# Group norm, cumulative-softmax gating between two channel projections, residual and ReLU

A Trainium2 kernel in raw Bass, and a series of changes to it. Each change is traced through the code, then its result is given.

Each of the 64 images passes through a software pipeline of slots: slot k does statistics for image k, the first projection for image k - 1, and so on up to the store of image k - 7. Every engine has its own instruction stream, with the first eight slots unrolled, a `Fori` loop over turns of eight, and an unrolled tail. The buffers `xt`, `wt` and `wsq1` are rings of eight, while `units[0]` and `units[1]` serve the first projection and the two spreads and `units[2]` serves the output projection. Softmax work is done for two images at a time, split into three bf16 parts, and restacked by DMA. Counting semaphores order the engines: each wait inside a slot compares against a count computed from the slot number and the stage's lag.

## The reference

~~~python
import numpy as np
import jax
import jax.numpy as jnp
def _softmax(x, axis=-1):
    return jax.nn.softmax(x, axis=axis)
def _gelu(x):
    return jax.nn.gelu(x, approximate=True)
def _silu(x):
    return jax.nn.silu(x)
def _sigmoid(x):
    return jax.nn.sigmoid(x)
def _layernorm(x, axis=-1, eps=1e-5):
    m = jnp.mean(x, axis=axis, keepdims=True)
    v = jnp.var(x, axis=axis, keepdims=True)
    return (x - m) / jnp.sqrt(v + eps)
def _scatter_add(tgt, idx, src, axis=0):
    return tgt.at[idx].add(src)
def _segment_sum(src, seg, n):
    return jax.ops.segment_sum(src, seg, n)
kernel_name = 'mk_conv_preact_d1_conv_nchw128_fff1d3'
def setup_inputs(seed: int = 0):
    np.random.seed(seed)
    _w = jnp.asarray
    def _rec_inputs():
        import jax
        import jax.numpy as jnp
        _gk = jax.random.key(seed)
        x = -0.0003972 + 0.9999 * jax.random.normal(jax.random.fold_in(_gk, 1), (64, 128, 64, 25), jnp.float32)
        return x
    x = _rec_inputs()
    def _L0_conv_setup():
        import jax, jax.numpy as jnp
        import numpy as np
        N_HEAD = 8
        key = jax.random.key(seed)
        ks = jax.random.split(key, 5)
        N, C, T, V = (64, 128, 64, 25)
        x = jax.random.normal(ks[0], (N, C, T, V), dtype=jnp.float32)
        Wa = jax.random.normal(ks[1], (C, C), dtype=jnp.float32) * (1.0 / np.sqrt(C))
        ba = jax.random.normal(ks[2], (C,), dtype=jnp.float32) * 0.01
        Wp = jax.random.normal(ks[3], (C, C), dtype=jnp.float32) * (1.0 / np.sqrt(C))
        bp = jax.random.normal(ks[4], (C,), dtype=jnp.float32) * 0.01
        temp = jnp.ones((N_HEAD, 1), dtype=jnp.float32)
        denom_bias = jnp.zeros((N_HEAD, 1, 1), dtype=jnp.float32)
        return {'x': x, 'Wa': Wa, 'ba': ba, 'Wp': Wp, 'bp': bp, 'temp': temp, 'denom_bias': denom_bias}
    _L0_conv_all = _L0_conv_setup()
    _L0_conv_in = {k: v for k, v in _L0_conv_all.items() if k in ('Wa', 'ba', 'Wp', 'bp', 'temp', 'denom_bias', )}
    del _L0_conv_all
    return {
        "x": x,
        "L0_conv_Wa": _L0_conv_in["Wa"],
        "L0_conv_ba": _L0_conv_in["ba"],
        "L0_conv_Wp": _L0_conv_in["Wp"],
        "L0_conv_bp": _L0_conv_in["bp"],
        "L0_conv_temp": _L0_conv_in["temp"],
        "L0_conv_denom_bias": _L0_conv_in["denom_bias"],
    }
def reference(x, L0_conv_Wa, L0_conv_ba, L0_conv_Wp, L0_conv_bp, L0_conv_temp, L0_conv_denom_bias):
    import jax
    import jax.numpy as jnp
    def _L0_conv_ref(x, Wa, ba, Wp, bp, temp, denom_bias):
        import jax, jax.numpy as jnp
        import numpy as np
        N_HEAD = 8
        N, C, T, V = x.shape
        H = N_HEAD
        hd = C // H
        res = x
        w = jnp.einsum('nctv,oc->notv', x, Wa) + ba[None, :, None, None]
        w = w.reshape(N, H, hd, T, V).transpose(0, 1, 3, 4, 2).reshape(N, H, T * V, hd)
        w_sq = w * w
        denom = jnp.maximum(jnp.cumsum(w_sq, axis=2), 1e-12)
        w_normed = w_sq / denom + denom_bias
        tmp = jnp.sum(w_normed, axis=-1) * temp
        Pi = jax.nn.softmax(tmp, axis=2)
        dots = jnp.cumsum(w_sq * Pi[..., None], axis=2) / (jnp.cumsum(Pi, axis=2) + 1e-08)[..., None]
        attn = 1.0 / (1.0 + dots)
        y = -(w * Pi[..., None]) * attn
        y = y.reshape(N, H, T, V, hd).transpose(0, 1, 4, 2, 3).reshape(N, C, T, V)
        y = jnp.einsum('nctv,oc->notv', y, Wp) + bp[None, :, None, None]
        y = y + res
        return jax.nn.relu(y)
    def _gn(v, G=32, eps=1e-5):
        B_, C_, H_, W_ = v.shape
        g = v.reshape(B_, G, C_ // G, H_, W_)
        m = jnp.mean(g, axis=(2, 3, 4), keepdims=True)
        s = jnp.var(g, axis=(2, 3, 4), keepdims=True)
        return ((g - m) / jnp.sqrt(s + eps)).reshape(v.shape)
    def _ln_c(v, eps=1e-6):
        m = jnp.mean(v, axis=1, keepdims=True)
        s = jnp.var(v, axis=1, keepdims=True)
        return (v - m) / jnp.sqrt(s + eps)
    def _ln_t(v, eps=1e-5):
        m = jnp.mean(v, axis=-1, keepdims=True)
        s = jnp.var(v, axis=-1, keepdims=True)
        return (v - m) / jnp.sqrt(s + eps)
    def _to_tokens(v):
        B_, C_, H_, W_ = v.shape
        return v.reshape(B_, C_, H_ * W_).transpose(0, 2, 1)
    def _from_tokens(t, like):
        B_, C_, H_, W_ = like.shape
        return t.transpose(0, 2, 1).reshape(B_, C_, H_, W_)
    x = x + _L0_conv_ref(_gn(x), L0_conv_Wa, L0_conv_ba, L0_conv_Wp, L0_conv_bp, L0_conv_temp, L0_conv_denom_bias)
    return x
_drawn_inputs = setup_inputs
def setup_inputs(seed=0):
    import zlib
    import numpy as np
    out = dict(_drawn_inputs(seed))
    spreads = {'L0_conv_temp': (1.0, 0.6), 'L0_conv_denom_bias': (0.0, 2.0)}
    factors = {'L0_conv_Wa': 25.622, 'L0_conv_ba': 200.0, 'L0_conv_Wp': 25.876, 'L0_conv_bp': 8.0}
    for name, (base, spread) in spreads.items():
        noise = np.random.default_rng([zlib.crc32(name.encode()), seed]).standard_normal(out[name].shape)
        drawn = base * np.exp(spread * noise) if base else spread * noise
        out[name] = jnp.asarray(drawn.astype(out[name].dtype))
    for name, factor in factors.items():
        out[name] = (out[name] * factor).astype(out[name].dtype)
    return out
~~~

## The kernel

This version passes the check below.

~~~python
import concourse.bass as bass
from concourse import mybir
from contextlib import ExitStack
N, C, T, V = 64, 128, 64, 25
TV = T * V
HEADS, GROUPS = 8, 32
HD = C // HEADS
BATCH, QUARTERS, EIGHTHS, PARTS = 2, 4, 8, 3
Q, EI = TV // QUARTERS, TV // EIGHTHS
HALF = TV // 2
RING = 8
STAT, WIDE, HEAD, SOFT, SCAN, PROJ, STORE = 0, 1, 2, 4, 5, 6, 7
SLOTS = N + STORE
GN_EPS, CUM_EPS, DENOM_MIN = 1e-5, 1e-8, 1e-12
FLOOR = 2.0 ** -64
LN_SCALE = 2.0 ** -32
MATRICES = ["ident", "group4", "mean_spread", "before", "same", "same_eps", "first_eps", "shift"]
BANK = 512
def pieces(lo, hi):
    out = []
    while lo < hi:
        end = min(hi, (lo // BANK + 1) * BANK)
        out.append((lo, end))
        lo = end
    return out
def conv_preact(nc, x, wa_t, wp_t, chan, rows, mats, sel, pick, group32, out):
    f32, bf16 = mybir.dt.float32, mybir.dt.bfloat16
    ALU, ACT, AX = mybir.AluOpType, mybir.ActivationFunctionType, mybir.AxisListType
    x_v = x.rearrange("n c t v -> n c (t v)")
    out_v = out.rearrange("n c t v -> n c (t v)")
    with ExitStack() as ctx:
        def sb(name, shape, dtype=f32):
            return ctx.enter_context(nc.sbuf_tensor(name, shape, dtype))
        def sem(name):
            return ctx.enter_context(nc.semaphore(name))
        xt = [sb(f"x{i}", [C, TV]) for i in range(RING)]
        wt = [sb(f"w{i}", [C, TV]) for i in range(RING)]
        wsq1 = [sb(f"wsq1_{i}", [C, TV]) for i in range(RING)]
        wsq = [sb(f"wsq{i}", [C, TV]) for i in range(2)]
        cum = [sb(f"cum{i}", [C, TV]) for i in range(2)]
        wa_sb, wp_sb = sb("wa", [C, C]), sb("wp", [C, C])
        wa_scaled = [sb(f"wa_scaled{i}", [C, C]) for i in range(2)]
        residual = [sb(f"residual{i}", [C, C]) for i in range(RING)]
        m_sb = sb("mats", [C, len(MATRICES), C])
        mat = {name: m_sb[:, i, :] for i, name in enumerate(MATRICES)}
        sel_f = sb("sel_f", [PARTS * 32, 2 * BATCH, C])
        sel_sb = sb("sel", [PARTS * 32, 2 * BATCH, C], bf16)
        pick_sb = sb("pick", [C, 2 * BATCH, 32])
        headw = sb("headw", [C, 2 * BATCH, 32])
        group_sb = sb("group32", [C, GROUPS])
        chan_sb = sb("chan", [C, 3])
        rows_sb = sb("rows", [C, 2 + EIGHTHS])
        c_row = sb("c_row", [C, 1])
        eps_gn = sb("eps_gn", [C, 1])
        gsum = sb("gsum", [C, RING])
        negm = sb("negm", [C, RING])
        ssq = sb("ssq", [C, RING])
        lvar = sb("lvar", [C, RING])
        rstd = sb("rstd", [C, RING])
        rstd1 = sb("rstd1", [C, RING])
        nmr = sb("nmr", [C, RING])
        bias_w = sb("bias_w", [C, RING])
        bias_o = sb("bias_o", [C, RING])
        E = sb("E", [C, EI])
        Ef = sb("Ef", [C, EI + 1])
        D = sb("D", [C, EI])
        spread_f = sb("spread_f", [C, 2, EI])
        rest = sb("rest", [C, 2, EI])
        parts = sb("parts", [C, PARTS, 2 * EI], bf16)
        stack = [sb(f"stack{i}", [PARTS * 32, QUARTERS, 2 * EI], bf16) for i in range(2)]
        rho, Nr = spread_f[:, 0, :], spread_f[:, 1, :]
        qmax, qmax8, rmax, ebias, esum = (sb("qmax", [C, 1]), sb("qmax8", [C, EIGHTHS]), sb("rmax", [C, 1]),
                                          sb("ebias", [C, 1]), sb("esum", [C, 1]))
        sums = sb("sums", [C, 2])
        nrs = sb("nrs", [C, 1])
        units = [ctx.enter_context(nc.psum_tensor(f"unit{i}", [C, 2 * BANK], f32)) for i in range(3)]
        head_ps = ctx.enter_context(nc.psum_tensor("head_ps", [C, BANK], f32))
        stat_ps = ctx.enter_context(nc.psum_tensor("stat_ps", [C, BANK], f32))
        W_UNITS, O_UNIT, R_UNITS, N_UNITS = (0, 1), 2, (0, 1), (0, 1)
        consts_loaded, setup_dve = sem("consts_loaded"), sem("setup_dve")
        x_loaded = [sem(f"x_loaded{i}") for i in range(RING)]
        stored = [sem(f"stored{i}") for i in range(RING)]
        gsum_ps, gsum_done, mean_ps, negm_done = sem("gsum_ps"), sem("gsum_done"), sem("mean_ps"), sem("negm_done")
        ssq_done, var_ps, lvar_done, rstd_done = sem("ssq_done"), sem("var_ps"), sem("lvar_done"), sem("rstd_done")
        nmr_done, bias_o_done, bias_ps, bias_w_done = (sem("nmr_done"), sem("bias_o_done"), sem("bias_ps"),
                                                       sem("bias_w_done"))
        wa_scaled_done, rstd1_done, residual_done = sem("wa_scaled_done"), sem("rstd1_done"), sem("residual_done")
        w_ps, wsq_done, w_done = sem("w_ps"), sem("wsq_done"), sem("w_done")
        cum_done, clamp_done, lncum_done, rcum_done = (sem("cum_done"), sem("clamp_done"), sem("lncum_done"),
                                                       sem("rcum_done"))
        wsq1_done, ratio_done, head_done = sem("wsq1_done"), sem("ratio_done"), sem("head_done")
        qmax_done, qmax8_done, qmax_ps, rmax_done, ebias_done = (sem("qmax_done"), sem("qmax8_done"), sem("qmax_ps"),
                                                                 sem("rmax_done"), sem("ebias_done"))
        e_done, floor_done, sums_ps, sums_done, d_done = (sem("e_done"), sem("floor_done"), sem("sums_ps"),
                                                          sem("sums_done"), sem("d_done"))
        prev_done, nrs_done, neg_done, re_done, rho_done, q_done, n_done = (sem("prev_done"), sem("nrs_done"), sem("neg_done"), sem("re_done"),
                                                                  sem("rho_done"), sem("q_done"), sem("n_done"))
        hi_done, rest_done, mid_done, lo_done = sem("hi_done"), sem("rest_done"), sem("mid_done"), sem("lo_done")
        stacked = [sem("stacked0"), sem("stacked1")]
        pool_passed, sp_passed = sem("pool_passed"), sem("sp_passed")
        rho_ps, g_done, lng_done, rg_done = sem("rho_ps"), sem("g_done"), sem("lng_done"), sem("rg_done")
        n_ps, wn_done, y_done, o_ps, o_done = sem("n_ps"), sem("wn_done"), sem("y_done"), sem("o_ps"), sem("o_done")
        loads = [(wa_sb, wa_t), (wp_sb, wp_t), (m_sb, mats), (sel_f, sel), (pick_sb, pick), (group_sb, group32),
                 (chan_sb, chan), (rows_sb, rows)]
        SETUP = 16 * len(loads)
        def halves(h):
            return slice(h * HALF, (h + 1) * HALF)
        def run_slots(eng, slot, last_turn=N // RING):
            for k in range(RING):
                slot(k, 0, k, lambda lag, k=k: k - lag >= 0)
            with eng.Fori(1, last_turn) as turn:
                for u in range(RING):
                    slot(turn * RING + u, turn, u, lambda lag: True)
            for k in range(last_turn * RING, SLOTS):
                slot(k, k // RING, k % RING, lambda lag, k=k: k - lag < N)
        def batches(turn, u):
            return turn * (RING // BATCH) + ((u - SOFT) // BATCH + 1)
        def softmax_slot(u, there):
            return u % BATCH == 0 and there(SOFT)
        block = ctx.enter_context(nc.Block())
        @block.sync
        def _(sp):
            for t, src in loads:
                sp.dma_start(t[:], src).then_inc(consts_loaded, 16)
            for n in range(RING):
                sp.dma_start(xt[n][:, :], x_v[n, :, :]).then_inc(x_loaded[n], 16)
            def slot(k, turn, u, there):
                if there(STORE):
                    up = (u - STORE) % RING
                    sp.wait_ge(o_done, 2 * (k - STORE) + 2)
                    if not isinstance(k, int) or k + 1 < N:
                        sp.dma_start(xt[up][:, :], x_v[k + 1, :, :]).then_inc(x_loaded[up], 16)
                    sp.dma_start(out_v[k - STORE, :, :], wt[up][:, :]).then_inc(stored[up], 16)
                if softmax_slot(u, there):
                    b1 = batches(turn, u)
                    at = (u // BATCH) % 2
                    if there(STORE):
                        sp.wait_ge(n_ps, 2 * (k - STORE) + 2)
                        sp.sem_inc(sp_passed, 1)
                    for p, done in enumerate((hi_done, mid_done, lo_done)):
                        sp.wait_ge(done, b1)
                        sp.sem_inc(sp_passed, 1)
                        for j in range(QUARTERS):
                            sp.dma_start(stack[at][32 * p:32 * p + 32, j, :],
                                         parts[32 * j:32 * j + 32, p, :]).then_inc(stacked[at], 16)
            run_slots(sp, slot, N // RING - 1)
            for u in range(RING):
                sp.wait_ge(stored[u], 16 * (N // RING))
        @block.tensor
        def _(pe):
            pe.wait_ge(consts_loaded, SETUP)
            pe.wait_ge(setup_dve, 4)
            def slot(k, turn, u, there):
                softmax = softmax_slot(u, there)
                b1 = batches(turn, u)
                def spread(lag, which, done_sem, unit_of, free):
                    s, at = (u - lag) % BATCH, ((u - lag + SOFT) // BATCH) % 2
                    rows_done = QUARTERS * PARTS * 16
                    pe.wait_ge(stacked[at], rows_done * (turn * (RING // BATCH // 2) + ((u - lag) // BATCH // 2 + 1)))
                    for h in range(2):
                        free(h)
                        for odd in range(2):
                            for j in (2 * h, 2 * h + 1):
                                start = (2 * (j % 2) + odd) * EI
                                for lo, hi in pieces(start, start + EI):
                                    src = which * EI + lo - start
                                    last = nc.tensor.matmul(units[unit_of[h]][:, lo:hi],
                                                            sel_sb[:, odd * BATCH + s, :],
                                                            stack[at][:, j, src:src + hi - lo], start=True,
                                                            stop=True, skip_group_check=True)
                        last.then_inc(done_sem, 1)
                def spread_n():
                    def free(h):
                        pe.wait_ge(g_done, 2 * (k - SCAN) + h + 1)
                    spread(SCAN, 1, n_ps, N_UNITS, free)
                def spread_rho():
                    def free(h):
                        if there(WIDE):
                            pe.wait_ge(w_done, 2 * (k - WIDE) + h + 1)
                        else:
                            pe.wait_ge(wn_done, 2 * (k - SCAN - 1) + h + 1)
                    spread(SCAN, 0, rho_ps, R_UNITS, free)
                def wide(h):
                    if h == 0:
                        pe.wait_ge(wa_scaled_done, k - WIDE + 1)
                    if True:
                        if there(SCAN + 1):
                            pe.wait_ge(wn_done, 2 * (k - SCAN - 1) + h + 1)
                        elif there(HEAD):
                            pe.wait_ge(w_done, 2 * (k - HEAD) + h + 1)
                        for lo, hi in pieces(0, HALF):
                            last = nc.tensor.matmul(units[W_UNITS[h]][:, lo:hi], wa_scaled[(u - WIDE) % 2][:, :],
                                                    xt[(u - WIDE) % RING][:, h * HALF + lo:h * HALF + hi],
                                                    start=True, stop=True)
                        last.then_inc(w_ps, 1)
                def project(h):
                    up = (u - PROJ) % RING
                    if h == 0:
                        pe.wait_ge(residual_done, k - PROJ + 1)
                    if h == 1 or there(PROJ + 1):
                        pe.wait_ge(o_done, 2 * (k - PROJ) + h)
                    cuts = pieces(0, HALF)
                    for lo, hi in cuts:
                        nc.tensor.matmul(units[O_UNIT][:, lo:hi], residual[up][:, :],
                                         xt[up][:, h * HALF + lo:h * HALF + hi], start=True, stop=False)
                    if h == 0:
                        pe.wait_ge(y_done, k - PROJ + 1)
                    for lo, hi in cuts:
                        last = nc.tensor.matmul(units[O_UNIT][:, lo:hi], wp_sb[:, :],
                                                wt[up][:, h * HALF + lo:h * HALF + hi], start=False, stop=True)
                    last.then_inc(o_ps, 1)
                def heads():
                    s = (u - HEAD) % BATCH
                    pe.wait_ge(ratio_done, k - HEAD + 1)
                    if s == 0 and there(SOFT):
                        pe.wait_ge(sums_done, b1)
                        pe.wait_ge(prev_done, b1)
                    for odd in range(2):
                        for j in range(QUARTERS):
                            at = (2 * j + odd) * EI
                            last = nc.tensor.matmul(head_ps[32 * j:32 * j + 32, 0:EI],
                                                    headw[:, odd * BATCH + s, :],
                                                    cum[(u - HEAD) % 2][:, at:at + EI],
                                                    start=(s == 0 and odd == 0), stop=(s == BATCH - 1 and odd == 1),
                                                    skip_group_check=True)
                    last.then_inc(head_done, 1)
                def row_max():
                    pe.wait_ge(qmax8_done, b1)
                    nc.tensor.matmul(head_ps[:, EI:EI + EIGHTHS], mat["same"], qmax8[:, :], start=True, stop=True,
                                     skip_group_check=True).then_inc(qmax_ps, 1)
                def row_sums():
                    pe.wait_ge(floor_done, b1)
                    col = head_ps[:, Q:Q + 1]
                    nc.tensor.matmul(col, mat["before"], esum[:, :], start=True, stop=False, skip_group_check=True)
                    nc.tensor.matmul(col, mat["same_eps"], esum[:, :], start=False, stop=True, skip_group_check=True)
                    nc.tensor.matmul(head_ps[:, Q + 1:Q + 2], mat["same"], esum[:, :], start=True, stop=True,
                                     skip_group_check=True)
                    col = head_ps[:, Q + 2:Q + 3]
                    nc.tensor.matmul(col, mat["shift"], Ef[:, EI:EI + 1], start=True, stop=False,
                                     skip_group_check=True)
                    nc.tensor.matmul(col, mat["first_eps"], esum[:, :], start=False, stop=True,
                                     skip_group_check=True).then_inc(sums_ps, 1)
                def group_sums():
                    pe.wait_ge(x_loaded[u], (turn + 1) * 16)
                    if there(STAT + 1):
                        pe.wait_ge(bias_w_done, k)
                    for j in range(QUARTERS):
                        last = nc.tensor.matmul(stat_ps[32 * j:32 * j + 32, 0:Q], group_sb[:, :],
                                                xt[u][:, j * Q:(j + 1) * Q], start=True, stop=True,
                                                skip_group_check=True)
                    last.then_inc(gsum_ps, 1)
                def group_mean():
                    pe.wait_ge(gsum_done, k + 1)
                    nc.tensor.matmul(stat_ps[:, Q:Q + 1], mat["mean_spread"], gsum[:, u:u + 1], start=True,
                                     stop=True, skip_group_check=True).then_inc(mean_ps, 1)
                def group_var():
                    pe.wait_ge(ssq_done, k + 1)
                    nc.tensor.matmul(stat_ps[:, Q + 1:Q + 2], mat["group4"], ssq[:, u:u + 1], start=True,
                                     stop=True, skip_group_check=True).then_inc(var_ps, 1)
                def bias():
                    pe.wait_ge(nmr_done, k + 1)
                    nc.tensor.matmul(stat_ps[:, Q + 2:Q + 3], wa_sb[:, :], nmr[:, u:u + 1], start=True, stop=True,
                                     skip_group_check=True).then_inc(bias_ps, 1)
                if there(STAT):
                    group_sums()
                if there(WIDE):
                    wide(0)
                if there(STAT):
                    group_mean()
                if there(WIDE):
                    wide(1)
                if softmax:
                    row_max()
                if there(PROJ):
                    project(0)
                if there(SCAN):
                    spread_rho()
                if there(STAT):
                    group_var()
                if there(PROJ):
                    project(1)
                if softmax:
                    row_sums()
                if there(STAT):
                    bias()
                if there(HEAD):
                    heads()
                if there(SCAN):
                    spread_n()
            run_slots(pe, slot)
        @block.scalar
        def _(act):
            act.preload_act_table_set("natural_log_exp_and_others")
            act.wait_ge(setup_dve, 4)
            def slot(k, turn, u, there):
                b1 = batches(turn, u)
                m, um = k - WIDE, (u - WIDE) % RING
                c = cum[(u - WIDE) % 2]
                g = wsq1[(u - SCAN) % RING]
                if there(WIDE):
                    act.wait_ge(bias_w_done, m + 1)
                    if there(WIDE + 2):
                        act.wait_ge(ratio_done, m - 1)
                    if there(WIDE + RING):
                        act.wait_ge(stored[um], 16 * (turn + (u - WIDE) // RING))
                    for h in range(2):
                        act.wait_ge(w_ps, 2 * m + h + 1)
                        ps = units[W_UNITS[h]][:, 0:HALF]
                        act.activation(wsq[um % 2][:, halves(h)], ps, ACT.Square,
                                       bias=bias_w[:, um:um + 1]).then_inc(wsq_done, 1)
                        act.activation(wt[um][:, halves(h)], ps, ACT.Identity,
                                       bias=bias_w[:, um:um + 1]).then_inc(w_done, 1)
                if softmax_slot(u, there):
                    act.wait_ge(ebias_done, b1)
                    act.activation(E[:, :], head_ps[:, 0:EI], ACT.Exp, bias=ebias[:, :],
                                   accum_out=esum[:, :]).then_inc(e_done, 1)
                if there(STAT):
                    act.wait_ge(negm_done, k + 1)
                    act.activation(wsq1[u][:, :], xt[u][:, :], ACT.Square, bias=negm[:, u:u + 1],
                                   accum_out=ssq[:, u:u + 1]).then_inc(ssq_done, 1)
                if there(WIDE):
                    act.wait_ge(clamp_done, m + 1)
                    act.activation(c[:, :], c[:, :], ACT.Ln).then_inc(lncum_done, 1)
                if there(STAT):
                    act.wait_ge(var_ps, k + 1)
                    act.activation(lvar[:, u:u + 1], stat_ps[:, Q + 1:Q + 2], ACT.Ln, bias=eps_gn[:, :],
                                   scale=1.0 / (C // GROUPS * TV)).then_inc(lvar_done, 1)
                    act.wait_ge(lvar_done, k + 1)
                    act.activation(rstd[:, u:u + 1], lvar[:, u:u + 1], ACT.Exp, scale=-0.5).then_inc(rstd_done, 1)
                if there(WIDE):
                    act.wait_ge(lncum_done, m + 1)
                    act.activation(c[:, :], c[:, :], ACT.Exp, scale=-1.0).then_inc(rcum_done, 1)
                if there(SCAN):
                    act.wait_ge(g_done, 2 * (k - SCAN) + 2)
                    act.activation(g[:, :], g[:, :], ACT.Ln, scale=LN_SCALE).then_inc(lng_done, 1)
                    act.wait_ge(lng_done, k - SCAN + 1)
                    act.activation(g[:, :], g[:, :], ACT.Exp, scale=-1.0).then_inc(rg_done, 1)
            run_slots(act, slot)
        @block.gpsimd
        def _(pool):
            pool.wait_ge(consts_loaded, SETUP)
            def slot(k, turn, u, there):
                b1 = batches(turn, u)
                if there(PROJ):
                    um = (u - PROJ) % RING
                    pool.wait_ge(rg_done, k - PROJ + 1)
                    pool.wait_ge(wn_done, 2 * (k - PROJ) + 2)
                    pool.tensor_tensor(wt[um][:, :], wt[um][:, :], wsq1[um][:, :], ALU.mult).then_inc(y_done, 1)
                if there(HEAD):
                    c, q = cum[(u - HEAD) % 2], wsq[(u - HEAD) % 2]
                    pool.wait_ge(rcum_done, k - HEAD + 1)
                    pool.tensor_tensor(c[:, :], c[:, :], q[:, :], ALU.mult).then_inc(ratio_done, 1)
                if there(WIDE):
                    um = (u - WIDE) % RING
                    pool.wait_ge(wsq_done, 2 * (k - WIDE) + 2)
                    pool.sem_inc(pool_passed, 1)
                    pool.tensor_scalar(wsq1[um][:, :], wsq[um % 2][:, :], 1.0, 1.0, ALU.add,
                                       ALU.mult).then_inc(wsq1_done, 1)
                if there(STAT):
                    pool.wait_ge(rstd_done, k + 1)
                    pool.sem_inc(pool_passed, 1)
                    pool.tensor_scalar(wa_scaled[u % 2][:, :], wa_sb[:, :], rstd[:, u:u + 1], 1.0, ALU.mult,
                                       ALU.mult).then_inc(wa_scaled_done, 1)
                    pool.tensor_scalar(rstd1[:, u:u + 1], rstd[:, u:u + 1], 1.0, 1.0, ALU.add,
                                       ALU.mult).then_inc(rstd1_done, 1)
                    pool.wait_ge(rstd1_done, k + 1)
                    pool.sem_inc(pool_passed, 1)
                    pool.tensor_scalar(residual[u][:, :], mat["ident"], rstd1[:, u:u + 1], 1.0, ALU.mult,
                                       ALU.mult).then_inc(residual_done, 1)
                if softmax_slot(u, there):
                    both = spread_f[:, :, :].rearrange("p a b -> p (a b)")
                    left = rest[:, :, :].rearrange("p a b -> p (a b)")
                    pool.wait_ge(hi_done, b1)
                    pool.tensor_tensor(left, both, parts[:, 0, :], ALU.subtract).then_inc(rest_done, 1)
                    pool.wait_ge(mid_done, b1)
                    pool.tensor_tensor(parts[:, 2, :], left, parts[:, 1, :], ALU.subtract).then_inc(lo_done, 1)
            run_slots(pool, slot)
        @block.vector
        def _(dve):
            dve.wait_ge(consts_loaded, SETUP)
            dve.memset(eps_gn[:, :], GN_EPS).then_inc(setup_dve, 1)
            dve.tensor_copy(sel_sb[:, :, :], sel_f[:, :, :]).then_inc(setup_dve, 1)
            dve.tensor_scalar(headw[:, :, :], pick_sb[:, :, :], chan_sb[:, 2:3], None, ALU.mult).then_inc(setup_dve, 1)
            dve.tensor_scalar(c_row[:, :], rows_sb[:, 1:2], float(HD), rows_sb[:, 0:1], ALU.mult,
                              ALU.mult).then_inc(setup_dve, 1)
            dve.wait_ge(setup_dve, 4)
            def slot(k, turn, u, there):
                softmax = softmax_slot(u, there)
                b1 = batches(turn, u)
                both = spread_f[:, :, :].rearrange("p a b -> p (a b)")
                left = rest[:, :, :].rearrange("p a b -> p (a b)")
                c = cum[(u - WIDE) % 2]
                def project(h, lag):
                    up = (u - lag) % RING
                    dve.wait_ge(o_ps, 2 * (k - lag) + h + 1)
                    dve.scalar_tensor_tensor(out=wt[up][:, halves(h)], in0=units[O_UNIT][:, 0:HALF],
                                             scalar=bias_o[:, up:up + 1], in1=xt[up][:, halves(h)], op0=ALU.add,
                                             op1=ALU.max).then_inc(o_done, 1)
                def times_n(h):
                    um = (u - SCAN) % RING
                    dve.wait_ge(n_ps, 2 * (k - SCAN) + h + 1)
                    dve.tensor_tensor(wt[um][:, halves(h)], units[N_UNITS[h]][:, 0:HALF], wt[um][:, halves(h)],
                                      ALU.mult).then_inc(wn_done, 1)
                def running_sum(h):
                    q = wsq[(u - WIDE) % 2]
                    dve.wait_ge(wsq_done, 2 * (k - WIDE) + h + 1)
                    if h:
                        dve.wait_ge(cum_done, 2 * (k - WIDE) + 1)
                    elif there(WIDE + 2):
                        dve.wait_ge(head_done, k - WIDE - 1)
                    dve.tensor_tensor_scan(c[:, halves(h)], q[:, halves(h)], q[:, halves(h)],
                                           c[:, HALF - 1:HALF] if h else 0.0, ALU.add,
                                           ALU.bypass).then_inc(cum_done, 1)
                def clamp():
                    dve.wait_ge(cum_done, 2 * (k - WIDE) + 2)
                    dve.tensor_scalar(c[:, :], c[:, :], DENOM_MIN, None, ALU.max).then_inc(clamp_done, 1)
                def scan(h):
                    m, g = k - SCAN, wsq1[(u - SCAN) % RING]
                    if h == 0:
                        dve.wait_ge(wsq1_done, m + 1)
                    dve.wait_ge(rho_ps, 2 * m + h + 1)
                    if h:
                        dve.wait_ge(g_done, 2 * m + 1)
                    dve.tensor_tensor_scan(g[:, halves(h)], units[R_UNITS[h]][:, 0:HALF], g[:, halves(h)],
                                           g[:, HALF - 1:HALF] if h else 1.0, ALU.mult, ALU.add).then_inc(g_done, 1)
                def group_sum():
                    dve.wait_ge(gsum_ps, k + 1)
                    dve.reduce_sum(gsum[:, u:u + 1], stat_ps[:, 0:Q], axis=AX.X).then_inc(gsum_done, 1)
                def group_mean():
                    dve.wait_ge(mean_ps, k + 1)
                    dve.tensor_scalar(negm[:, u:u + 1], stat_ps[:, Q:Q + 1], -1.0 / (C // GROUPS * TV), None,
                                      ALU.mult).then_inc(negm_done, 1)
                def shifts():
                    dve.wait_ge(rstd_done, k + 1)
                    dve.tensor_tensor(nmr[:, u:u + 1], negm[:, u:u + 1], rstd[:, u:u + 1], ALU.mult).then_inc(nmr_done, 1)
                    dve.wait_ge(nmr_done, k + 1)
                    dve.tensor_tensor(bias_o[:, u:u + 1], nmr[:, u:u + 1], chan_sb[:, 1:2],
                                      ALU.add).then_inc(bias_o_done, 1)
                def bias_of_w():
                    dve.wait_ge(bias_ps, k + 1)
                    dve.tensor_tensor(bias_w[:, u:u + 1], stat_ps[:, Q + 2:Q + 3], chan_sb[:, 0:1],
                                      ALU.add).then_inc(bias_w_done, 1)
                def soft_max():
                    dve.wait_ge(head_done, b1 * BATCH)
                    dve.reduce_max(qmax[:, :], head_ps[:, 0:EI], axis=AX.X).then_inc(qmax_done, 1)
                    dve.wait_ge(qmax_done, b1)
                    dve.tensor_scalar(qmax8[:, :], rows_sb[:, 2:2 + EIGHTHS], qmax[:, :], None,
                                      ALU.mult).then_inc(qmax8_done, 1)
                def soft_bias():
                    dve.wait_ge(qmax_ps, b1)
                    dve.reduce_max(rmax[:, :], head_ps[:, EI:EI + EIGHTHS], axis=AX.X).then_inc(rmax_done, 1)
                    dve.wait_ge(rmax_done, b1)
                    dve.scalar_tensor_tensor(out=ebias[:, :], in0=rmax[:, :], scalar=c_row[:, :], in1=c_row[:, :],
                                             op0=ALU.add, op1=ALU.subtract, reverse1=True).then_inc(ebias_done, 1)
                def soft_floor():
                    dve.wait_ge(e_done, b1)
                    dve.tensor_scalar(Ef[:, 1:EI + 1], E[:, :], FLOOR, None, ALU.max).then_inc(floor_done, 1)
                def soft_reciprocal():
                    dve.wait_ge(floor_done, b1)
                    dve.reciprocal(rho, Ef[:, 1:EI + 1]).then_inc(re_done, 1)
                    dve.tensor_scalar(Nr, E[:, :], 1.0 / FLOOR, 1.0, ALU.mult, ALU.min).then_inc(q_done, 1)
                def soft_sums():
                    dve.wait_ge(sums_ps, b1)
                    dve.tensor_copy(sums[:, :], head_ps[:, Q:Q + 2]).then_inc(sums_done, 1)
                    dve.tensor_copy(Ef[:, 0:1], head_ps[:, Q + 2:Q + 3]).then_inc(prev_done, 1)
                    dve.wait_ge(sums_done, b1)
                    dve.reciprocal(nrs[:, :], sums[:, 1:2]).then_inc(nrs_done, 1)
                    dve.tensor_tensor_scan(D[:, :], E[:, :], E[:, :], sums[:, 0:1], ALU.add,
                                           ALU.bypass).then_inc(d_done, 1)
                    dve.wait_ge(nrs_done, b1)
                    dve.tensor_scalar(nrs[:, :], nrs[:, :], -LN_SCALE, None, ALU.mult).then_inc(neg_done, 1)
                    dve.wait_ge(prev_done, b1)
                    dve.wait_ge(re_done, b1)
                    dve.tensor_tensor(rho, Ef[:, 0:EI], rho, ALU.mult).then_inc(rho_done, 1)
                    dve.wait_ge(neg_done, b1)
                    dve.wait_ge(d_done, b1)
                    dve.wait_ge(q_done, b1)
                    dve.scalar_tensor_tensor(out=Nr, in0=Nr, scalar=nrs[:, :], in1=D[:, :], op0=ALU.mult,
                                             op1=ALU.mult).then_inc(n_done, 1)
                def soft_hi():
                    dve.wait_ge(rho_done, b1)
                    dve.wait_ge(n_done, b1)
                    if there(SOFT + BATCH):
                        wait_parts(turn, u)
                    dve.tensor_copy(parts[:, 0, :], both).then_inc(hi_done, 1)
                def soft_mid():
                    dve.wait_ge(rest_done, b1)
                    dve.tensor_copy(parts[:, 1, :], left).then_inc(mid_done, 1)
                def wait_parts(turn, u):
                    last = (u // BATCH - 1) % 2
                    n = turn * (RING // BATCH // 2) + ((u - SOFT - BATCH) // BATCH // 2 + 1)
                    dve.wait_ge(stacked[last], QUARTERS * PARTS * 16 * n)
                if there(STAT):
                    group_sum()
                if softmax:
                    soft_max()
                if there(STORE):
                    project(1, STORE)
                if there(STAT):
                    group_mean()
                if there(WIDE):
                    running_sum(0)
                if softmax:
                    soft_bias()
                if there(WIDE):
                    running_sum(1)
                    clamp()
                if there(PROJ):
                    project(0, PROJ)
                if there(SCAN):
                    scan(0)
                    scan(1)
                if softmax:
                    soft_floor()
                    soft_reciprocal()
                if there(STAT):
                    shifts()
                if softmax:
                    soft_sums()
                    soft_hi()
                    soft_mid()
                if there(STAT):
                    bias_of_w()
                if there(SCAN):
                    times_n(0)
                    times_n(1)
            run_slots(dve, slot)
def kernel(**inputs):
    import numpy as np
    import concourse.bacc as bacc
    from concourse.bass_utils import run_bass_kernel_spmd
    f = np.float32
    c = np.arange(C)
    eighth, sample, head = c // (HEADS * BATCH), c // HEADS % BATCH, c % HEADS
    same = (sample[:, None] == sample) & (head[:, None] == head)
    made = {
        "ident": c[:, None] == c,
        "group4": c[:, None] // 4 == c // 4,
        "mean_spread": c[:, None] % 32 == c // 4,
        "before": same & (eighth[:, None] < eighth),
        "same": same,
        "same_eps": same * CUM_EPS,
        "first_eps": (same & (eighth[None, :] == 0)) * CUM_EPS,
        "shift": c[:, None] + HEADS * BATCH == c,
    }
    mats = np.stack([made[n].astype(f) for n in MATRICES], axis=1)
    r = np.arange(32)
    sel = np.zeros((PARTS * 32, 2 * BATCH, C), f)
    pick = np.zeros((C, 2 * BATCH, 32), f)
    for odd in range(2):
        for s in range(BATCH):
            mine = (r // (HEADS * BATCH) == odd) & (r // HEADS % BATCH == s)
            row_of = mine & (r % HEADS == c[:, None] // HD)
            pick[:, odd * BATCH + s, :] = row_of
            sel[:, odd * BATCH + s, :] = np.tile(row_of.T, (PARTS, 1))
    group32 = (c[:, None] // 4 == np.arange(GROUPS)).astype(f)
    temp = np.asarray(inputs["L0_conv_temp"]).reshape(HEADS)
    denom_bias = np.asarray(inputs["L0_conv_denom_bias"]).reshape(HEADS)
    chan = np.stack([np.asarray(inputs["L0_conv_ba"]), np.asarray(inputs["L0_conv_bp"]), np.repeat(temp, HD)], axis=1)
    rows = np.concatenate([np.tile(temp, C // HEADS)[:, None], np.tile(denom_bias, C // HEADS)[:, None],
                           (eighth[:, None] == np.arange(EIGHTHS)).astype(f)], axis=1)
    arrays = {
        "x": np.asarray(inputs["x"]),
        "wa_t": np.ascontiguousarray(np.asarray(inputs["L0_conv_Wa"]).T),
        "wp_t": np.ascontiguousarray(np.asarray(inputs["L0_conv_Wp"]).T),
        "chan": np.ascontiguousarray(chan), "rows": np.ascontiguousarray(rows), "mats": np.ascontiguousarray(mats),
        "sel": sel, "pick": pick, "group32": group32,
    }
    nc = bacc.Bacc("TRN2", target_bir_lowering=False, num_devices=1)
    args = [nc.dram_tensor(f"in_{n}", a.shape, mybir.dt.from_np(a.dtype), kind="ExternalInput").ap() for n, a in arrays.items()]
    args.append(nc.dram_tensor("out", (N, C, T, V), mybir.dt.float32, kind="ExternalOutput").ap())
    conv_preact(nc, *args)
    r = run_bass_kernel_spmd(nc, [{f"in_{n}": a for n, a in arrays.items()}], core_ids=[0])
    return r.results[0]["out"]
~~~

## The check

Each version is built for the chip and then run in the instruction-level simulator with its race detector on. The run must end, and the outputs must be finite and agree with the reference within bounds. A version can fail by a data race (a PSUM bank conflict among them), a semaphore race, a deadlock, NaN or inf, wrong values, a read of memory that it has not written, or a refusal by the build. The simulator fills memory that was never written with NaN and refuses most reads of bytes that still belong to an earlier tile.

## Change 1, to the kernel above

~~~diff
--- before.py
+++ after.py
@@ -128,9 +128,10 @@
                 if there(STORE):
                     up = (u - STORE) % RING
                     sp.wait_ge(o_done, 2 * (k - STORE) + 2)
+                    sp.dma_start(out_v[k - STORE, :, :], xt[up][:, :]).then_inc(stored[up], 16)
                     if not isinstance(k, int) or k + 1 < N:
+                        sp.wait_ge(stored[up], 16 * (turn + (u - STORE) // RING + 1))
                         sp.dma_start(xt[up][:, :], x_v[k + 1, :, :]).then_inc(x_loaded[up], 16)
-                    sp.dma_start(out_v[k - STORE, :, :], wt[up][:, :]).then_inc(stored[up], 16)
                 if softmax_slot(u, there):
                     b1 = batches(turn, u)
                     at = (u // BATCH) % 2
@@ -301,8 +302,8 @@
                     act.wait_ge(bias_w_done, m + 1)
                     if there(WIDE + 2):
                         act.wait_ge(ratio_done, m - 1)
-                    if there(WIDE + RING):
-                        act.wait_ge(stored[um], 16 * (turn + (u - WIDE) // RING))
+                    if there(PROJ + 1):
+                        act.wait_ge(o_ps, 2 * (k - PROJ - 1) + 2)
                     for h in range(2):
                         act.wait_ge(w_ps, 2 * m + h + 1)
                         ps = units[W_UNITS[h]][:, 0:HALF]
@@ -393,14 +394,15 @@
                 def project(h, lag):
                     up = (u - lag) % RING
                     dve.wait_ge(o_ps, 2 * (k - lag) + h + 1)
-                    dve.scalar_tensor_tensor(out=wt[up][:, halves(h)], in0=units[O_UNIT][:, 0:HALF],
-                                             scalar=bias_o[:, up:up + 1], in1=xt[up][:, halves(h)], op0=ALU.add,
-                                             op1=ALU.max).then_inc(o_done, 1)
+                    x_half = xt[up][:, halves(h)]
+                    dve.scalar_tensor_tensor(out=x_half, in0=units[O_UNIT][:, 0:HALF], scalar=bias_o[:, up:up + 1],
+                                             in1=x_half, op0=ALU.add, op1=ALU.max).then_inc(o_done, 1)
                 def times_n(h):
                     um = (u - SCAN) % RING
                     dve.wait_ge(n_ps, 2 * (k - SCAN) + h + 1)
-                    dve.tensor_tensor(wt[um][:, halves(h)], units[N_UNITS[h]][:, 0:HALF], wt[um][:, halves(h)],
-                                      ALU.mult).then_inc(wn_done, 1)
+                    n_half = units[h][:, :].rearrange("p (b q) -> p b q", b=2)[:, :, 0:Q]
+                    w_half = wt[um][:, halves(h)].rearrange("p (b q) -> p b q", b=2)
+                    dve.tensor_tensor(w_half, n_half, w_half, ALU.mult).then_inc(wn_done, 1)
                 def running_sum(h):
                     q = wsq[(u - WIDE) % 2]
                     dve.wait_ge(wsq_done, 2 * (k - WIDE) + h + 1)
@@ -421,7 +423,7 @@
                     dve.wait_ge(rho_ps, 2 * m + h + 1)
                     if h:
                         dve.wait_ge(g_done, 2 * m + 1)
-                    dve.tensor_tensor_scan(g[:, halves(h)], units[R_UNITS[h]][:, 0:HALF], g[:, halves(h)],
+                    dve.tensor_tensor_scan(g[:, halves(h)], units[h][:, 0:HALF], g[:, halves(h)],
                                            g[:, HALF - 1:HALF] if h else 1.0, ALU.mult, ALU.add).then_inc(g_done, 1)
                 def group_sum():
                     dve.wait_ge(gsum_ps, k + 1)
~~~

The result is written over `xt`, stored from there ahead of the reload, ACT's wait before writing `wt` moves from `stored` to `o_ps`, and `times_n` reads `units[h]` through a two-bank view. Two things are to be checked: whether `n_half` names exactly the columns that `spread` writes, in `w_half`'s order, and whether the `o_ps` wait follows the last read of the old `wt[um]`.

`units[h][:, :]` has `2 * BANK` = 1024 columns, so the view with `b=2` has rows of 512, and `[:, :, 0:Q]` names columns 0 to 399 and 512 to 911. `w_half` splits its 800 columns into 0 to 399 and 400 to 799. In `spread` the starts `(2 * (j % 2) + odd) * EI` are 0, 400, 200 and 600, each 200 wide, so the matmuls fill columns 0 to 799; `pieces` cuts at 512 without moving anything. `wide` also fills `pieces(0, HALF)`, 0 to 799. Columns 800 to 911 of `unit0` are outside both, and the first `times_n(0)` reads them.

The view also skips columns 400 to 511 and pairs column 512 + q with `w_half` column 400 + q. That fault shows only in the product, after the operands are read.

The other place holds. In slot k the old `wt[um]` is image k - 9, and `o_ps` at 2(k - 6) counts both halves through image k - 7, so the `project` matmuls that read it are over. The vector engine still reads PSUM that was never written.

Verdict: it reads memory that it has not written, or goes out of bounds.

Result: the version read memory that it had not written, or went out of bounds.

~~~text
RuntimeError: Attempt to read data for psum tensor unit0 (id: 1) accessed memory that's partially uninitialized
~~~

## Change 2, to the kernel above

~~~diff
--- before.py
+++ after.py
@@ -301,8 +301,8 @@
                     act.wait_ge(bias_w_done, m + 1)
                     if there(WIDE + 2):
                         act.wait_ge(ratio_done, m - 1)
-                    if there(WIDE + RING):
-                        act.wait_ge(stored[um], 16 * (turn + (u - WIDE) // RING))
+                    if there(PROJ + 1):
+                        act.wait_ge(o_ps, 2 * (k - PROJ - 1) + 2)
                     for h in range(2):
                         act.wait_ge(w_ps, 2 * m + h + 1)
                         ps = units[W_UNITS[h]][:, 0:HALF]
~~~

Before the scalar engine overwrites `wt[um]`, its wait on `stored[um]` is replaced by a wait on `o_ps`, taken from slot `PROJ + 1` onward. Two things are to be checked: whether that `o_ps` count places the overwrite after the store DMA has read the old `wt[um]`, and whether it places the overwrite after the vector `project` has finished writing the old `wt[um]`.

In slot k the scalar engine writes image k - 1 over image k - 9. The sync engine stores image k - 9 in its slot k - 2 and issues the load of image k behind it, in slot k - 1. The write also waits for `w_ps`, from `wide` in tensor slot k, where `group_sums` has first waited for `x_loaded[u]` of image k. Store and load both span 128 partitions on the SP queue, so both use all 16 rings. The Trainium skill, "DMA: Bandwidth & Descriptors", states that when a later descriptor of a ring completes, an earlier one has finished reading. Slot 64 has no load; there `spread_rho` of slot 63 has waited for the 16-engine `stacked` transfers issued behind the store in slot 62. The old buffer has been read.

The `o_ps` count is 2(k - 6), both halves of image k - 7. Before its matmuls, the tensor `project(1)` waits for `o_done` at 2(k - 7) + 1. Both vector writes of every image through k - 8 are then complete, image k - 9 included.

Verdict: it passes the check.

Result: the version passed the check.

## Change 3, on top of change 2

~~~diff
--- before.py
+++ after.py
@@ -128,9 +128,10 @@
                 if there(STORE):
                     up = (u - STORE) % RING
                     sp.wait_ge(o_done, 2 * (k - STORE) + 2)
+                    sp.dma_start(out_v[k - STORE, :, :], xt[up][:, :]).then_inc(stored[up], 16)
                     if not isinstance(k, int) or k + 1 < N:
+                        sp.wait_ge(stored[up], 16 * (turn + (u - STORE) // RING + 1))
                         sp.dma_start(xt[up][:, :], x_v[k + 1, :, :]).then_inc(x_loaded[up], 16)
-                    sp.dma_start(out_v[k - STORE, :, :], wt[up][:, :]).then_inc(stored[up], 16)
                 if softmax_slot(u, there):
                     b1 = batches(turn, u)
                     at = (u // BATCH) % 2
@@ -393,9 +394,9 @@
                 def project(h, lag):
                     up = (u - lag) % RING
                     dve.wait_ge(o_ps, 2 * (k - lag) + h + 1)
-                    dve.scalar_tensor_tensor(out=wt[up][:, halves(h)], in0=units[O_UNIT][:, 0:HALF],
-                                             scalar=bias_o[:, up:up + 1], in1=xt[up][:, halves(h)], op0=ALU.add,
-                                             op1=ALU.max).then_inc(o_done, 1)
+                    x_half = xt[up][:, halves(h)]
+                    dve.scalar_tensor_tensor(out=x_half, in0=units[O_UNIT][:, 0:HALF], scalar=bias_o[:, up:up + 1],
+                                             in1=x_half, op0=ALU.add, op1=ALU.max).then_inc(o_done, 1)
                 def times_n(h):
                     um = (u - SCAN) % RING
                     dve.wait_ge(n_ps, 2 * (k - SCAN) + h + 1)
~~~

The vector `project` writes its result over `xt[up]`, and the sync engine stores from `xt[up]` and waits on `stored[up]` before reloading that buffer. Two things are to be checked: whether the `stored[up]` count is reached only once the store of image `k - STORE` has completed, and whether the `o_ps` wait in the scalar block follows the last read of the old `wt[um]`.

Each store adds 16 to `stored[up]`. For image 0, k = 7, turn 0 and u = 7, so `turn + (u - STORE) // RING + 1` is 1. For image 1, k = 8, turn 1 and u = 0, the floor division gives -1 and the value is 1. For image 8, k = 15, it is 2. Each equals the stores issued on that semaphore so far, this one included, and the preceding one was awaited eight slots earlier. The full count therefore means that this store has landed, and only then is the reload issued. The store itself follows `o_done` at 2(k - 7) + 2, when both halves of `xt[up]` hold the result. The tensor engine is not disturbed either: half h is overwritten after `o_ps` for half h, and the other half is a disjoint slice. The scalar `ACT.Square` read the buffer before `ssq_done`, which `var_ps`, `rstd_done`, `residual_done` and so `o_ps` follow.

`wt[up]` is now read last by the `wp_sb` matmuls, after `y_done`. In scalar slot k the overwritten image is k - 9, while `o_ps` at 2(k - 6) covers images through k - 7. MATMULs complete in program order (the Trainium skill, "TensorE: Matmul & The Clock Gate"), so those reads are over.

Verdict: it passes the check.

Result: the version passed the check.
